# Filler matmuls on the tensor engine between the gated-mix stage and the third normalisation's transposes

A Trainium2 kernel in raw Bass, reviewed for correctness before it was run.

## The reference

~~~python
import numpy as np
import jax
import jax.numpy as jnp
def _softmax(x, axis=-1):
    return jax.nn.softmax(x, axis=axis)
def _gelu(x):
    return jax.nn.gelu(x, approximate=True)
def _silu(x):
    return jax.nn.silu(x)
def _sigmoid(x):
    return jax.nn.sigmoid(x)
def _layernorm(x, axis=-1, eps=1e-05):
    m = jnp.mean(x, axis=axis, keepdims=True)
    v = jnp.var(x, axis=axis, keepdims=True)
    return (x - m) / jnp.sqrt(v + eps)
def _scatter_add(tgt, idx, src, axis=0):
    return tgt.at[idx].add(src)
def _segment_sum(src, seg, n):
    return jax.ops.segment_sum(src, seg, n)
kernel_name = 'mk_perceiver_d1_seqx_r8_b615aa'
def setup_inputs(seed: int=0):
    np.random.seed(seed)
    _w = jnp.asarray
    def _rec_inputs():
        import jax
        import jax.numpy as jnp
        _rk = jax.random.key(seed)
        x = -0.0002928 + 1 * jax.random.normal(jax.random.fold_in(_rk, 1), (32, 32, 128), jnp.float32)
        _lenS = 32 - jax.random.randint(jax.random.fold_in(_rk, 7), (32,), 0, max(1, 32 // 4) + 1, jnp.int32)
        _lenS2 = 257 - jax.random.randint(jax.random.fold_in(_rk, 8), (32,), 0, max(1, 257 // 4) + 1, jnp.int32)
        _ctx_1024P = jax.random.normal(jax.random.fold_in(_rk, 11), (32, 16, 128), jnp.float32)
        _ctx_1024c = jax.random.dirichlet(jax.random.fold_in(_rk, 511), 0.3 * jnp.ones((16,), jnp.float32), (32, 257))
        _ctx_1024t = jnp.einsum('bsk,bkd->bsd', _ctx_1024c, _ctx_1024P)
        _ctx_1024t = _ctx_1024t * jax.lax.rsqrt(jnp.mean(jnp.square(_ctx_1024t)) + 1e-12) * 0.953939
        ctx_1024 = 4.13588e-05 + 0.999923 * (_ctx_1024t + 0.3 * jax.random.normal(jax.random.fold_in(_rk, 611), (32, 257, 128), jnp.float32))
        return (x, ctx_1024)
    x, ctx_1024 = _rec_inputs()
    def _L0_xattn_setup():
        import jax, jax.numpy as jnp
        import numpy as np
        FEATURE_DIM = 128
        NUM_HEADS = 16
        HEAD_DIM = FEATURE_DIM // NUM_HEADS
        key = jax.random.key(seed)
        ks = jax.random.split(key, 11)
        B, SQ, SKV, D = (4, 128, 256, FEATURE_DIM)
        s = 1.0 / np.sqrt(D)
        return {'query': jax.random.normal(ks[0], (B, SQ, D), jnp.float32), 'key': jax.random.normal(ks[1], (B, SKV, D), jnp.float32), 'value': jax.random.normal(ks[2], (B, SKV, D), jnp.float32), 'wq': jax.random.normal(ks[3], (D, D), jnp.float32) * s, 'bq': jnp.zeros((D,), jnp.float32), 'wk': jax.random.normal(ks[4], (D, D), jnp.float32) * s, 'bk': jnp.zeros((D,), jnp.float32), 'wv': jax.random.normal(ks[5], (D, D), jnp.float32) * s, 'bv': jnp.zeros((D,), jnp.float32), 'wo': jax.random.normal(ks[6], (D, D), jnp.float32) * s, 'bo': jnp.zeros((D,), jnp.float32)}
    _L0_xattn_all = _L0_xattn_setup()
    _L0_xattn_in = {k: v for k, v in _L0_xattn_all.items() if k in ('wq', 'bq', 'wk', 'bk', 'wv', 'bv', 'wo', 'bo')}
    del _L0_xattn_all
    def _L0_attn_setup():
        import jax, jax.numpy as jnp
        import numpy as np
        B_, T_, D_ = (8, 512, 128)
        def _reference_tuple_inner(u, WA, WB, WAf, WBf, w1, w2, b, Wc):
            bsz, seq_len, _ = u.shape
            xf = jnp.concatenate([u[:, :1], jnp.einsum('btd,ed->bte', u[:, 1:], WB)], axis=1)
            xb = jnp.concatenate([jnp.einsum('btd,ed->bte', u[:, 1:], WBf), u[:, -1:]], axis=1)
            gamma = jax.nn.sigmoid(xf @ w1.T + xb @ w2.T + b)
            y = gamma * (xf + xb) + (1.0 - gamma) * u
            final_output = jax.nn.sigmoid(y @ Wc.T).reshape(bsz, seq_len)
            return (y, gamma, final_output)
        key = jax.random.key(seed)
        ks = jax.random.split(key, 9)
        s = 1.0 / np.sqrt(D_)
        return {'u': jax.random.normal(ks[0], (B_, T_, D_), dtype=jnp.float32), 'WA': jax.random.uniform(ks[1], (D_, D_), jnp.float32, -s, s), 'WB': jax.random.uniform(ks[2], (D_, D_), jnp.float32, -s, s), 'WAf': jax.random.uniform(ks[3], (D_, D_), jnp.float32, -s, s), 'WBf': jax.random.uniform(ks[4], (D_, D_), jnp.float32, -s, s), 'w1': jax.random.uniform(ks[5], (1, D_), jnp.float32, -s, s), 'w2': jax.random.uniform(ks[6], (1, D_), jnp.float32, -s, s), 'b': jnp.zeros((1,), dtype=jnp.float32), 'Wc': jax.random.uniform(ks[7], (1, D_), jnp.float32, -s, s)}
    _L0_attn_all = _L0_attn_setup()
    _L0_attn_in = {k: v for k, v in _L0_attn_all.items() if k in ('WA', 'WB', 'WAf', 'WBf', 'w1', 'w2', 'b', 'Wc')}
    del _L0_attn_all
    def _L0_ffn_setup():
        import jax, jax.numpy as jnp
        import numpy as np
        E = 8
        TOPK = 2
        D = 128
        F = 512
        B, S = (2, 64)
        def _gmm(x, W, expert_onehot):
            return jnp.einsum('te,td,edf->tf', expert_onehot, x, W)
        key = jax.random.key(seed)
        k1, k2, k3, k4, k5 = jax.random.split(key, 5)
        scale_d = 1.0 / np.sqrt(D)
        scale_f = 1.0 / np.sqrt(F)
        return {'inputs': jax.random.normal(k1, (B, S, D), jnp.float32), 'gate_kernel': jax.random.normal(k2, (D, E), jnp.float32) * scale_d, 'w0': jax.random.normal(k3, (E, D, F), jnp.float32) * scale_d, 'w1': jax.random.normal(k4, (E, D, F), jnp.float32) * scale_d, 'wo': jax.random.normal(k5, (E, F, D), jnp.float32) * scale_f}
    _L0_ffn_all = _L0_ffn_setup()
    _L0_ffn_in = {k: v for k, v in _L0_ffn_all.items() if k in ('gate_kernel', 'w0', 'w1', 'wo')}
    del _L0_ffn_all
    return {'x': x, 'ctx_1024': ctx_1024, 'L0_xattn_wq': _L0_xattn_in['wq'], 'L0_xattn_bq': _L0_xattn_in['bq'], 'L0_xattn_wk': _L0_xattn_in['wk'], 'L0_xattn_bk': _L0_xattn_in['bk'], 'L0_xattn_wv': _L0_xattn_in['wv'], 'L0_xattn_bv': _L0_xattn_in['bv'], 'L0_xattn_wo': _L0_xattn_in['wo'], 'L0_xattn_bo': _L0_xattn_in['bo'], 'L0_attn_WA': _L0_attn_in['WA'], 'L0_attn_WB': _L0_attn_in['WB'], 'L0_attn_WAf': _L0_attn_in['WAf'], 'L0_attn_WBf': _L0_attn_in['WBf'], 'L0_attn_w1': _L0_attn_in['w1'], 'L0_attn_w2': _L0_attn_in['w2'], 'L0_attn_b': _L0_attn_in['b'], 'L0_attn_Wc': _L0_attn_in['Wc'], 'L0_ffn_gate_kernel': _L0_ffn_in['gate_kernel'], 'L0_ffn_w0': _L0_ffn_in['w0'], 'L0_ffn_w1': _L0_ffn_in['w1'], 'L0_ffn_wo': _L0_ffn_in['wo']}
def reference(x, ctx_1024, L0_xattn_wq, L0_xattn_bq, L0_xattn_wk, L0_xattn_bk, L0_xattn_wv, L0_xattn_bv, L0_xattn_wo, L0_xattn_bo, L0_attn_WA, L0_attn_WB, L0_attn_WAf, L0_attn_WBf, L0_attn_w1, L0_attn_w2, L0_attn_b, L0_attn_Wc, L0_ffn_gate_kernel, L0_ffn_w0, L0_ffn_w1, L0_ffn_wo):
    import jax
    import jax.numpy as jnp
    def _L0_xattn_ref(query, key, value, wq, bq, wk, bk, wv, bv, wo, bo):
        import jax, jax.numpy as jnp
        import numpy as np
        FEATURE_DIM = 128
        NUM_HEADS = 16
        HEAD_DIM = FEATURE_DIM // NUM_HEADS
        B, SQ, D = query.shape
        H, HD = (NUM_HEADS, HEAD_DIM)
        q = (query @ wq.T + bq).reshape(B, SQ, H, HD).transpose(0, 2, 1, 3)
        k = (key @ wk.T + bk).reshape(B, -1, H, HD).transpose(0, 2, 1, 3)
        v = (value @ wv.T + bv).reshape(B, -1, H, HD).transpose(0, 2, 1, 3)
        scores = jnp.einsum('bhqd,bhkd->bhqk', q, k) / jnp.sqrt(jnp.asarray(HD, q.dtype))
        attn = jax.nn.softmax(scores, axis=-1)
        ctx = jnp.einsum('bhqk,bhkd->bhqd', attn, v)
        ctx = ctx.transpose(0, 2, 1, 3).reshape(B, SQ, D)
        return ctx @ wo.T + bo
    def _L0_attn_ref(u, WA, WB, WAf, WBf, w1, w2, b, Wc):
        import jax, jax.numpy as jnp
        import numpy as np
        B_, T_, D_ = (8, 512, 128)
        def _reference_tuple_inner(u, WA, WB, WAf, WBf, w1, w2, b, Wc):
            bsz, seq_len, _ = u.shape
            xf = jnp.concatenate([u[:, :1], jnp.einsum('btd,ed->bte', u[:, 1:], WB)], axis=1)
            xb = jnp.concatenate([jnp.einsum('btd,ed->bte', u[:, 1:], WBf), u[:, -1:]], axis=1)
            gamma = jax.nn.sigmoid(xf @ w1.T + xb @ w2.T + b)
            y = gamma * (xf + xb) + (1.0 - gamma) * u
            final_output = jax.nn.sigmoid(y @ Wc.T).reshape(bsz, seq_len)
            return (y, gamma, final_output)
        return _reference_tuple_inner(u, WA, WB, WAf, WBf, w1, w2, b, Wc)[0]
    def _L0_ffn_ref(inputs, gate_kernel, w0, w1, wo):
        import jax, jax.numpy as jnp
        import numpy as np
        E = 8
        TOPK = 2
        D = 128
        F = 512
        B, S = (2, 64)
        def _gmm(x, W, expert_onehot):
            return jnp.einsum('te,td,edf->tf', expert_onehot, x, W)
        dtype = inputs.dtype
        gate_logits = jnp.einsum('bsd,de->bse', inputs, gate_kernel)
        weights, selected_experts = jax.lax.top_k(gate_logits, TOPK)
        weights = jax.nn.softmax(weights.astype(jnp.float32), axis=-1).astype(dtype)
        inputs_2d = jnp.reshape(inputs, (-1, D))
        flat_sel = jnp.ravel(selected_experts)
        sort_idx = jnp.argsort(flat_sel)
        rep = jnp.repeat(inputs_2d, TOPK, axis=0)
        sorted_hidden = jnp.take(rep, sort_idx, axis=0)
        T = flat_sel.shape[0]
        group_sizes = jnp.zeros((E,), jnp.int32).at[flat_sel].add(1)
        expert_ids = jnp.repeat(jnp.arange(E), group_sizes, total_repeat_length=T)
        onehot = jax.nn.one_hot(expert_ids, E, dtype=dtype)
        layer_1 = _gmm(sorted_hidden, w0, onehot)
        layer_2 = _gmm(sorted_hidden, w1, onehot)
        intermediate = jax.nn.silu(layer_1) * layer_2
        layer_3 = _gmm(intermediate, wo, onehot)
        unsort = jnp.take(layer_3, jnp.argsort(sort_idx), axis=0)
        combined = unsort * jnp.ravel(weights)[:, None]
        out = jnp.sum(combined.reshape(-1, TOPK, D), axis=1)
        return out.reshape(inputs.shape).astype(dtype)
    x = x + _L0_xattn_ref(_layernorm(x, axis=-1), ctx_1024, ctx_1024, L0_xattn_wq, L0_xattn_bq, L0_xattn_wk, L0_xattn_bk, L0_xattn_wv, L0_xattn_bv, L0_xattn_wo, L0_xattn_bo)
    x = x + _L0_attn_ref(_layernorm(x, axis=-1), L0_attn_WA, L0_attn_WB, L0_attn_WAf, L0_attn_WBf, L0_attn_w1, L0_attn_w2, L0_attn_b, L0_attn_Wc)
    x = x + _L0_ffn_ref(_layernorm(x, axis=-1), L0_ffn_gate_kernel, L0_ffn_w0, L0_ffn_w1, L0_ffn_wo)
    return x
_drawn_inputs = setup_inputs
def setup_inputs(seed=0):
    import zlib
    import numpy as np
    out = dict(_drawn_inputs(seed))
    spreads = {'L0_xattn_bq': (0.0, 0.1),
     'L0_xattn_bk': (0.0, 0.1),
     'L0_xattn_bv': (0.0, 0.1),
     'L0_xattn_bo': (0.0, 0.1)}
    factors = {}
    for name, (base, spread) in spreads.items():
        noise = np.random.default_rng([zlib.crc32(name.encode()), seed]).standard_normal(out[name].shape)
        drawn = base * np.exp(spread * noise) if base else spread * noise
        out[name] = jnp.asarray(drawn.astype(out[name].dtype))
    for name, factor in factors.items():
        out[name] = (out[name] * factor).astype(out[name].dtype)
    return out
~~~

## The kernel before

This version passed the check below.

Parts that the change does not touch are left out, as marked.

~~~python
from contextlib import ExitStack
import concourse.bass as bass
from concourse import mybir
F32 = mybir.dt.float32
F32R = mybir.dt.float32r
BF16 = mybir.dt.bfloat16
I32 = mybir.dt.int32
U32 = mybir.dt.uint32
ALU = mybir.AluOpType
ACT = mybir.ActivationFunctionType
AX = mybir.AxisListType
B, SQ, D = 32, 32, 128
SKV = 257
SKP = 258
HF = D // 2
KEYS = 256
H, HD = 16, 8
G, J = 4, 4
TOK = B * SQ
NT = TOK // 128
BPT = 128 // SQ
E, F, FC = 8, 512, 4
HALF = TOK // 2
HT = NT // 2
TOPK = 2
SLOT_TILES = (TOPK * TOK + E * 127) // 128
SLOT_BUFS = 4
TABLE_ROWS = TOPK * TOK
ROW = D + 2
EPS = 1e-5
Q_SCALE = float(HD) ** -0.5
W_Q0, W_Q1, W_K, W_V, W_O, W_B, W_BF = (slice(n * D, (n + 1) * D) for n in range(7))
V_BQ0, V_BQ1, V_BK, V_BV, V_W1, V_W2, V_B = (slice(n, n + 1) for n in range(7))
def build(nc, x, ctx_keys, ctx_last, weights, vectors, rows, gate, w01, wo, out):
    with ExitStack() as stack:
        def sb(name, shape, dt=F32):
            return stack.enter_context(nc.sbuf_tensor(name, shape, dt))
        def sem(name):
            return stack.enter_context(nc.semaphore(name))
# ... lines 40 to 126 left out
        table = nc.dram_tensor("table", (TABLE_ROWS + 1, ROW), F32).ap()
        bank = [stack.enter_context(nc.psum_tensor(f"bank{n}", [128, 512], F32)) for n in range(8)]
# ... lines 129 to 410 left out
                    act.wait_ge(max_ready, G * BPT * i + (G * k + g + 1))
                    act.activation(p_sb[p][:, g, :], s_bank[g][:, 0:SKV], ACT.Exp, bias=neg_max[p][:, g:g + 1],
                                   accum_out=sum_last[:, 0, bass.ds(BPT * i + k, 1), g]
                                   ).then_inc(probs_ready, 1)
            def turned(i, k, first=False):
                act.wait_ge(pt_done, 2 * BPT * i + 2 * (k + 1))
                if not (first and k < 2):
                    act.wait_ge(pv_done, BPT * i + (k - 1))
                act.activation(pt_sb[k % 2][:, 1, :], pt_bank[1][:], ACT.Copy).then_inc(pt1_ready, 1)
            def group(i, first=False, last=False):
                for k in range(BPT):
                    if first and k == 0:
                        keys_values(i, 0, True)
                        act.wait_ge(last_in, 16)
                        act.activation(last_rep[:], last_sb[:].unsqueeze(2).to_broadcast([128, B, SQ]), ACT.Copy
                                       ).then_inc(last_rep_ready, 1)
                        keys_values(i, 1, True)
                        last_values()
                    softmax(i, k, first)
                    if k < 2:
                        keys_values(i, k + 2, first)
                    elif not last:
                        keys_values(i + 1, k - 2)
                    turned(i, k, first)
            group(0, first=True)
            with act.Fori(1, B // BPT - 1) as i:
                group(i)
            group(B // BPT - 1, last=True)
            for n in range(2):
                act.wait_ge(att_turned, n + 1)
                act.activation(att_ft[:, half(n)], bank[n][:], ACT.Identity, bias=vec_sb[:, V_BV]).then_inc(att_ft_ready, 1)
            normalise(2, x1_tok, norm_tok)
            features(2, bank[4])
            for n in range(2):
                act.wait_ge(mix_done, 2 * n + 1)
                act.activation(xf_ft[:, half_batches(n), 1:SQ], bank[n][:].rearrange("p (b q) -> p b q", q=SQ)[:, :, 1:SQ],
                               ACT.Copy).then_inc(xf_ready, 1)
            for n in range(2):
                act.wait_ge(mix_turned, n + 1)
                for m in range(2):
                    gate_columns = bank[(6, 4)[n] + m][:, 0:2 * (D + 1)].rearrange("p (t c) -> p t c", c=D + 1)[:, :, D]
                    last = act.activation(gamma[:, HT * n + 2 * m:HT * n + 2 * m + 2], gate_columns, ACT.Sigmoid,
                                          bias=vec_sb[:, V_B])
                last.then_inc(gamma_ready, 1)
            normalise(3, x2_tok, rows_tok[:, :, 0, 0:D])
            features(3, bank[0])
            act.wait_ge(top_ready, 2)
            for c in range(TOPK):
                act.activation(rows_tok[:, :, c, D], top_d[:], ACT.Sigmoid,
                               scale=1.0 - 2.0 * c).then_inc(top_w_ready, 1)
            act.activation(table_loader[:], minus_half[:, 0:1], ACT.Silu)
            def slot_features(s):
                act.wait_ge(slot_turned, s + 1)
                if s >= 2:
                    act.wait_ge(up_half_done, s - 1)
                act.activation(slot_ft[s % 2][:], bank[7][:, 0:128], ACT.Copy).then_inc(slot_ft_ready, 1)
            slot_features(0)
            for s in range(SLOT_TILES):
                if s + 1 < SLOT_TILES:
                    slot_features(s + 1)
                act.wait_ge(gate_half_done, s + 1)
                if s >= 2:
                    act.wait_ge(hid_ready, s - 1)
                act.activation(silu_sb[s % 2][:], bank[s % 2][:], ACT.Silu).then_inc(silu_ready, 1)
        @block.tensor
        def _(pe):
            def keep_clock_up(products):
                for _ in range(products):
                    pe.matmul(bank[6][:], ident[:], w_sb[:, 0:512], start=True, stop=True)
            def turn(nth, n, src, dst):
                pe.wait_ge(normed[n], nth)
                for t in range(HT):
                    last = pe.transpose(dst[:, tile(t)], src[:, HT * n + t, :], ident[:])
                last.then_inc(norm_turned, 1)
            pe.wait_ge(last_in, 16)
            pe.wait_ge(w_in, 16)
            pe.matmul(kv_bank[:, 0:B], w_sb[:, W_K], last_sb[:], start=True, stop=True).then_inc(kl_done, 1)
            def keys_values(i, k, first=False):
                if first and k == 0:
                    pe.wait_ge(kl_ready, 1)
                else:
                    pe.wait_ge(k_ready, BPT * i + k)
                    pe.wait_ge(v_ready, BPT * i + k)
                pe.wait_ge(ctx_in[k], 16 * i + 16)
                pe.matmul(kv_bank[:, 0:KEYS], w_sb[:, W_K], ctx_sb[k][:], start=True, stop=True)
                for t in range(2):
                    last = pe.matmul(kv_bank[:, KEYS + 128 * t:KEYS + 128 * (t + 1)], ctx_sb[k][:, tile(t)],
                                     w_sb[:, W_V], start=True, stop=True)
                last.then_inc(kv_done, 1)
            def scores(i, k, first=False):
                pe.wait_ge(k_split_ready, BPT * i + (k + 1))
                pe.wait_ge(k_last_ready, BPT * i + (k + 1))
                pe.wait_ge(qbd_ready, BPT * i + (k + 1))
                for g in range(G):
                    if first and k == 0:
                        if g == 0:
                            pe.wait_ge(q_ready, 2)
                    else:
                        pe.wait_ge(probs_ready, G * BPT * i + (G * (k - 1) + g + 1))
                    half, heads = g // 2, slice(J * (g % 2), J * (g % 2 + 1))
                    for part in range(2):
                        last = pe.matmul(s_bank[g][:, 0:SKP],
                                         qbd_sb[k % 2][:, 2 * part + half, heads, :].rearrange("p h q -> p (h q)"),
                                         k_split[k % 2][:, half, :], start=(part == 0), stop=(part == 1))
                    last.then_inc(scores_done, 1)
            def turn_probs(i, k, first=False):
                pe.wait_ge(probs_ready, G * BPT * i + G * (k + 1))
                if first and k == 0:
                    pe.wait_ge(v_last_ready, 2)
                for t in range(2):
                    if not (first and k == 0):
                        pe.wait_ge((pt0_ready, pt1_ready)[t], BPT * i + k)
                    for g in range(G):
                        last = pe.transpose(pt_bank[t][:, tile(g)], p_sb[k % 2][:, g, tile(t)], ident[:])
                    last.then_inc(pt_done, 1)
            def weigh_values(i, k, first=False):
                pe.wait_ge(v_ready, BPT * i + (k + 1))
                pe.wait_ge(pt0_ready, BPT * i + (k + 1))
                pe.wait_ge(pt1_ready, BPT * i + (k + 1))
                if not (first and k == 0):
                    pe.wait_ge(o_taken, BPT * i + k)
                for g in range(G):
                    for t in range(2):
                        last = pe.matmul(o_bank[:, tile(g)], pt_sb[k % 2][:, t, tile(g)], v_sb[k][:, t, :],
                                         start=(t == 0), stop=(t == 1))
                last.then_inc(pv_done, 1)
            def group(i, first=False, last=False):
                for k in range(BPT):
                    more = not (last and k == BPT - 1)
                    after = (i, k + 1) if k < BPT - 1 else (i + 1, 0)
                    turn_probs(i, k, first)
                    if more:
                        scores(*after)
                    if k == 0:
                        keys_values(i, 3)
                    elif not last:
                        keys_values(i + 1, k - 1)
                    weigh_values(i, k, first)
            keys_values(0, 0, True)
            pe.wait_ge(consts_ready, 1)
            for n in range(2):
                turn(1, n, norm_tok, bank[4 + n])
            for n in range(2):
                pe.wait_ge(norm_ft_ready[n], 1)
                for h in range(2):
                    pe.matmul(bank[2 * n + h][:], w_sb[:, (W_Q0, W_Q1)[h]], norm_ft[:, half(n)],
                              start=True, stop=True).then_inc(q_done, 1)
            keys_values(0, 1)
            pe.wait_ge(last_rep_ready, 1)
            for t in range(NT):
                last = pe.matmul(bank[(7, 5)[t // HT]][:, tile(t % HT)],
                                 last_rep[:, BPT * t:BPT * (t + 1), :].rearrange("p b q -> p (b q)"),
                                 w_sb[:, W_V], start=True, stop=True)
                if t % HT == HT - 1:
                    last.then_inc(v_last_done, 1)
            scores(0, 0, True)
            keys_values(0, 2)
            group(0, first=True)
            with pe.Fori(1, B // BPT - 1) as i:
                group(i)
            group(B // BPT - 1, last=True)
            pe.wait_ge(att_ready, 1)
            def turn_att(t):
                return pe.transpose(bank[t // HT][:, tile(t % HT)], att_tok[:, t, :], ident[:])
            def output_product(n):
                pe.wait_ge(att_ft_ready, n + 1)
                for t in range(HT):
                    last = pe.matmul(bank[2 + n][:, tile(t)], att_ft[:, tile(HT * n + t)], w_sb[:, W_O],
                                     start=True, stop=True)
                last.then_inc(wo_done, 1)
            for t in range(HT):
                last = turn_att(t)
            last.then_inc(att_turned, 1)
            for t in range(HT, NT - 1):
                turn_att(t)
            output_product(0)
            pe.wait_ge(last_att_ready, 1)
            turn_att(NT - 1).then_inc(att_turned, 1)
            output_product(1)
            keep_clock_up(3)
            for n in range(2):
                turn(2, n, norm_tok, bank[4 + n])
            for n in range(2):
                pe.wait_ge(norm_ft_ready[n], 2)
                for m in range(2):
                    pe.matmul(bank[2 * m + n][:], w_sb[:, (W_B, W_BF)[m]], norm_ft[:, half(n)],
                              start=True, stop=True).then_inc(mix_done, 1)
            pe.wait_ge(turn_gate_ready, 1)
            for n in range(2):
                pe.wait_ge(xf_ready, n + 1)
                pe.wait_ge(xb_ready, n + 1)
                pe.wait_ge(edges_ready, n + 1)
                for t in range(HT):
                    b = slice(BPT * (HT * n + t), BPT * (HT * n + t + 1))
                    tokens = (xf_ft[:, b, :].rearrange("p b q -> p (b q)"), xb_ft[:, b, :].rearrange("p b q -> p (b q)"),
                              norm_ft[:, tile(HT * n + t)])
                    for m in range(3):
                        last = pe.matmul(mixed(n, t), tokens[m], turn_gate[m][:], start=(m == 0), stop=(m == 2))
                last.then_inc(mix_turned, 1)
            pe.wait_ge(gate_in, 16)
            for n in range(2):
                turn(3, n, rows_tok[:, :, 0, 0:D], bank[n])
            for n in range(2):
                pe.wait_ge(norm_ft_ready[n], 3)
                for t in range(HT):
                    last = pe.matmul(bank[2 + n][:, E * t:E * (t + 1)], norm_ft[:, tile(HT * n + t)], gate_sb[:],
                                     start=True, stop=True)
                last.then_inc(logits_done, 1)
            pe.wait_ge(chosen_ready, 1)
            pe.wait_ge(consts_ready, 10)
            pe.matmul(bank[6][:, 0:NT * E], before[:], chosen[:].rearrange("p t e -> p (t e)"),
                      start=True, stop=False, skip_group_check=True)
            for t in range(1, NT):
                last = pe.matmul(bank[6][:, t * E:NT * E], ones[:],
                                 chosen[:, 0:NT - t, :].rearrange("p t e -> p (t e)"),
                                 start=False, stop=(t == NT - 1), skip_group_check=True)
            last.then_inc(ranks_done, 1)
            for t in range(NT):
                last = pe.matmul(bank[7][:, 128:128 + E], ones[:], chosen[:, t, :], start=(t == 0),
                                 stop=(t == NT - 1))
            last.then_inc(ranks_done, 1)
            for n in range(TOPK * NT):
                if n % NT == 0:
                    pe.wait_ge(at_slot_ready, n // NT + 1)
                for part in range(2):
                    last = pe.matmul(bank[5][:, 0:SLOT_TILES], at_slot[:, n, :], row_in_tile[:, part, n, :],
                                     start=(n == 0 and part == 0), stop=(n == TOPK * NT - 1 and part == 1))
            last.then_inc(slot_row_done, 1)
            def turn_slots(s):
                pe.wait_ge(slot_in[s % SLOT_BUFS], slot_loads(s))
                if s >= 1:
                    pe.wait_ge(slot_ft_ready, s)
                pe.transpose(bank[7][:, 0:128], slot_sb[s % SLOT_BUFS][:, 0:D], ident[:]).then_inc(slot_turned, 1)
            def half_hidden(s, m):
                if m == 0:
                    pe.wait_ge(slot_ft_ready, s + 1)
                if s >= 2:
                    pe.wait_ge((silu_ready, hid_ready)[m], s - 1)
                pe.matmul(bank[2 * m + s % 2][:], slot_ft[s % 2][:],
                          w01_sb[:, bass.ds(expert[s], 1), m, :].rearrange("p e f -> p (e f)"),
                          start=True, stop=True).then_inc((gate_half_done, up_half_done)[m], 1)
            def turn_hidden(s):
                pe.wait_ge(hid_ready, s + 1)
                if s >= 1:
                    pe.wait_ge(hid_ft_ready, s)
                for c in range(FC):
                    last = pe.transpose(bank[4][:, tile(c)], hid_sb[s % 2][:, tile(c)], ident[:])
                last.then_inc(hid_turned, 1)
            def project(s):
                pe.wait_ge(hid_ft_ready, s + 1)
                if s >= 1:
                    pe.wait_ge(y_ready, s)
                for c in range(FC):
                    last = pe.matmul(bank[5][:, 0:D], hid_ft[s % 2][:, c, :],
                                     wo_sb[:, bass.ds(expert[s], 1), c, :].rearrange("p e d -> p (e d)"),
                                     start=(c == 0), stop=(c == FC - 1))
                last.then_inc(y_done, 1)
            pe.wait_ge(tile_expert_ready, 1)
            pe.wait_ge(expert_in, 32 * E)
            expert = {}
            def load_expert(s):
                expert[s] = pe.value_load(tile_expert[0:1, s:s + 1], min_val=0, max_val=E - 1)
            load_expert(0)
            turn_slots(0)
            for s in range(SLOT_TILES):
                half_hidden(s, 0)
                if s + 1 < SLOT_TILES:
                    load_expert(s + 1)
                if s >= 1:
                    turn_hidden(s - 1)
                if s + 1 < SLOT_TILES:
                    turn_slots(s + 1)
                half_hidden(s, 1)
                if s >= 1:
                    project(s - 1)
            turn_hidden(SLOT_TILES - 1)
            project(SLOT_TILES - 1)
        @block.vector
        def _(dve):
            steps = [0]
            def own(ins):
                steps[0] += 1
                ins.then_inc(dve_step, 1)
                dve.wait_ge(dve_step, steps[0])
            def statistics(n, src):
                for t in range(HT * n, HT * (n + 1)):
                    last = dve.bn_stats(stats[:, t, :], src[:, t, :])
                own(last)
                for t in range(HT * n, HT * (n + 1)):
                    last = dve.bn_aggr(mean_var[:, t, :], stats[:, t, :])
                own(last)
                if n == 0:
                    dve.tensor_scalar(minus_mean[:], mean_var[:, 0:HT, 0], -1.0, None, ALU.mult)
                dve.tensor_scalar(var_eps[:, half_tiles(n)], mean_var[:, half_tiles(n), 1], EPS, None, ALU.add
                                  ).then_inc(var_ready, 1)
            def normalise(nth, src, dst):
                dve.wait_ge(rstd_ready, nth)
                for t in range(HT, NT):
                    last = dve.tensor_scalar(dst[:, t, :], src[:, t, :], mean_var[:, t, 0:1],
                                             rstd[:, t:t + 1], ALU.subtract, ALU.mult)
                last.then_inc(normed[1], 1)
            def features(nth, src_bank):
                dve.wait_ge(norm_turned, 2 * nth)
                dve.tensor_copy(norm_ft[:, half(1)], src_bank[:]).then_inc(norm_ft_ready[1], 1)
            for n in range(2):
                dve.wait_ge(x_in[n], 16)
                statistics(n, x_tok)
            normalise(1, x_tok, norm_tok)
            dve.wait_ge(kl_ready, 1)
            halves = [(slice(HF * h, HF * (h + 1)), slice(HF * (1 - h), HF * (2 - h))) for h in range(2)]
            dve.tensor_copy(k_last_split[:, :, :, 1], k_last[:].unsqueeze(1).to_broadcast([128, 2, B]))
            for h, (same, _) in enumerate(halves):
                last = dve.tensor_copy(k_last_split[same, h, :, 0], k_last[same, :])
            own(last)
            for h, (same, other) in enumerate(halves):
                last = dve.tensor_tensor(k_last_split[other, h, :, 0], k_last[same, :],
                                         k_last_split[same, h, :, 0], ALU.subtract)
            last.then_inc(kl_split_ready, 1)
            features(1, bank[5])
            def queries():
                dve.wait_ge(vec_in, 16)
                for n in range(2):
                    for h in range(2):
                        dve.wait_ge(q_done, 1 + 2 * n + h)
                        last = dve.tensor_scalar(q_twice[:, h, half(n)], bank[2 * n + h][:],
                                                 vec_sb[:, (V_BQ0, V_BQ1)[h]], Q_SCALE, ALU.add, ALU.mult)
                    last.then_inc(q_ready, 1)
            def split_keys(i, k, first=False):
                p = k % 2
                dve.wait_ge(k_ready, BPT * i + (k + 1))
                if not (first and k < 2):
                    dve.wait_ge(scores_done, G * BPT * i + G * (k - 1))
                for h, (same, _) in enumerate(halves):
                    last = dve.tensor_copy(k_split[p][same, h, 0:KEYS], k_sb[p][same, :])
                last.then_inc(k_high_ready, 1)
                dve.wait_ge(k_high_ready, BPT * i + (k + 1))
                for h, (same, other) in enumerate(halves):
                    last = dve.tensor_tensor(k_split[p][other, h, 0:KEYS], k_sb[p][same, :], k_split[p][same, h, 0:KEYS],
                                             ALU.subtract)
                last.then_inc(k_split_ready, 1)
            def maxima(i, k, groups=range(G)):
                for g in groups:
                    dve.wait_ge(scores_done, G * BPT * i + (G * k + g + 1))
                    dve.tensor_reduce(neg_max[k % 2][:, g:g + 1], s_bank[g][:, 0:SKV], AX.X, ALU.max,
                                      negate=True).then_inc(max_ready, 1)
            def turned(i, k, first=False):
                dve.wait_ge(pt_done, 2 * BPT * i + (2 * k + 1))
                if not (first and k < 2):
                    dve.wait_ge(pv_done, BPT * i + (k - 1))
                dve.tensor_copy(pt_sb[k % 2][:, 0, :], pt_bank[0][:]).then_inc(pt0_ready, 1)
            def take_output(i, k):
                dve.wait_ge(pv_done, BPT * i + (k + 1))
                for j in range(J):
                    src = diagonal(o_bank, j)
                    dst = att_tok[SQ * k:SQ * (k + 1), bass.ds(i, 1), :].rearrange(
                        "p t (g j d) -> p (t g) j d", g=G, j=J)[:, :, j, :]
                    last = dve.tensor_copy(dst, src)
                last.then_inc(o_taken, 1)
            def diagonal(tensor, j):
                ap = tensor[SQ * j:SQ * (j + 1), HD * j:HD * (j + 1)].copy()
                (row, p), (one, d) = ap.ap
                return bass.AP(ap.tensor, ap.offset, [[row, p], [128 + J * HD, G], [one, d]])
            def spread_sums(t, js, ks):
                for j in js:
                    for k in ks:
                        src = sum_last[SQ * j:SQ * (j + 1), :, BPT * t.start:BPT * t.stop, :].rearrange(
                            "p s (t k) g -> p s t k g", k=BPT)[:, :, :, k, :]
                        dst = sum_last_tok[SQ * k:SQ * (k + 1), :, t, :].rearrange(
                            "p s t (g j) -> p s t g j", j=J)[:, :, :, :, j]
                        copy = dve.tensor_copy(dst, src)
                return copy
            earlier_tiles, last_tile = slice(0, NT - 1), slice(NT - 1, NT)
            def group(i, first=False, last=False):
                for k in range(BPT):
                    if first and k == 0:
                        split_keys(0, 0, True)
                        queries()
                        maxima(0, 0)
                        split_keys(0, 1, True)
                    more = not (last and k == BPT - 1)
                    after = (i, k + 1) if k < BPT - 1 else (i + 1, 0)
                    ahead = 1 if more and not (last and k > 0) else 0
                    if ahead:
                        maxima(*after, range(0, ahead))
                    turned(i, k, first)
                    if more:
                        maxima(*after, range(ahead, G))
                    if k < 2:
                        split_keys(i, k + 2, first)
                    elif not last:
                        split_keys(i + 1, k - 2)
                    if last and k == 2:
                        dve.wait_ge(sums_spread, 1)
                        dve.reciprocal(r_sum[:, earlier_tiles, :], sum_last_tok[:, 0, earlier_tiles, :]
                                       ).then_inc(sums_ready, 1)
                    if last and k == 3:
                        dve.wait_ge(last_kept, B - 2)
                        spread_sums(last_tile, range(J), (0, 1))
                    take_output(i, k)
                    if last and k < 2:
                        if k == 0:
# ... lines 812 to 938 left out
def kernel(**inputs):
# ... lines 940 to 945 left out
    arrays = {
# ... lines 947 to 951 left out
        "vectors": np.stack([np.tile(bq[0:HF], 2), np.tile(bq[HF:D], 2), a["L0_xattn_bk"], a["L0_xattn_bv"], a["L0_attn_w1"][0], a["L0_attn_w2"][0],
# ... lines 953 to 960 left out
    args = [nc.dram_tensor(name, v.shape, mybir.dt.from_np(v.dtype), kind="ExternalInput").ap()
            for name, v in arrays.items()]
    out = nc.dram_tensor("out", (TOK, D), F32, kind="ExternalOutput").ap()
# ... lines 964 to 967 left out
~~~

## The change

After the gated-mix products the tensor engine has nothing to do until the third normalisation's rows are ready, and an idle array falls back to its slow clock. The change issues four throwaway 512-column products there with the existing `keep_clock_up` helper, as is already done before the second normalisation's transposes. The following transposes, gate logits and rank products should then start on a fast clock. The products' results are never used.

~~~diff
--- before.py
+++ after.py
@@ -607,8 +607,9 @@
                     for m in range(3):
                         last = pe.matmul(mixed(n, t), tokens[m], turn_gate[m][:], start=(m == 0), stop=(m == 2))
                 last.then_inc(mix_turned, 1)
             pe.wait_ge(gate_in, 16)
+            keep_clock_up(4)
             for n in range(2):
                 turn(3, n, rows_tok[:, :, 0, 0:D], bank[n])
             for n in range(2):
                 pe.wait_ge(norm_ft_ready[n], 3)
~~~

## The check

The check is the build for the chip, then a run in the instruction-level simulator with its race detector on. The run must end, and the outputs must be finite and agree with the reference within bounds. The ways it can end:

A. it passes
B. a data race: two accesses to the same memory (SBUF, PSUM or DRAM) that nothing orders, a PSUM bank conflict among them
C. a semaphore race: a wait that different increments can meet, or an increment or clear that is not ordered with a wait and can change what the wait sees
D. deadlock or hang: instructions wait on each other for ever, whether the build finds the cycle, the simulator stops, or the run times out
E. NaN or inf turns up in an output or on the way
F. wrong values: finite, but they differ from the reference by more than the check allows
G. a read of memory that was never written or still holds another tile's data, or an access out of bounds
H. the build refuses the kernel: no space, an operand or instruction that the hardware rules do not allow, or a check of the builder such as low-precision accumulation
I. the chip stops the program with an error

## The review, before the run

The change adds four matmuls, `pe.matmul(bank[6][:], ident[:], w_sb[:, 0:512], start=True, stop=True)`. They come after the last `mix_turned` increment and `pe.wait_ge(gate_in, 16)`, and before `turn(3, ...)`.

**Bank 6 (highest risk).** The question is who still holds bank 6 at this point.
- ScalarE's gate code reads `bank[(6, 4)[n] + m][:, 0:2 * (D + 1)]`. So `mixed(0, t)` lies in banks 6 and 7, and `mixed(1, t)` in banks 4 and 5.
- Bank 6 therefore holds tiles 0 and 1 of the first half in columns 0 to 257. Columns 128 and 257 are the gate logits, and the rest is the mixed value.
- ScalarE reads it after `act.wait_ge(mix_turned, n + 1)`, in the Sigmoid that writes `gamma`.
- The other 128 columns of each tile must also be evacuated from PSUM to form `x2_tok`. GpSimd and DMA cannot read PSUM, so VectorE or ScalarE must read them. That code is not shown, but it can only follow `gamma_ready`.

**What orders those reads before the new writes.** After the half-0 mix products, the tensor engine passes these waits:
- `xf_ready` 2, `xb_ready` 2 and `edges_ready` 2, before the half-1 products;
- `gate_in` 16, a weight load.

ScalarE raises both `xf_ready` counts in a loop that finishes before its first `mix_turned` wait. They therefore say nothing about the Sigmoid. `xb_ready` and `edges_ready` announce inputs of the mix and have no reason to follow a read of its result. `gate_in` is a DMA count. No wait on `gamma_ready` or on the evacuation stands before `keep_clock_up(4)`.

The first wait that would cover the readers is inside `turn(3, ...)`: `pe.wait_ge(normed[n], nth)` with nth = 3. The third normalisation reads `x2_tok`, so it follows the evacuation. The filler is placed in front of that wait.

**Working it out.** Half 0 increments `mix_turned` to 1. PE then issues 12 half-1 matmuls of about 129 columns, followed at once by the filler. Meanwhile ScalarE must wake, run Sigmoids on banks 6 and 7 and raise `gamma_ready`, and only then can the mixed value be combined. The filler overwrites all 512 columns on all 128 partitions, including columns 0 to 257. This is an unordered write after read against ScalarE, and against the evacuating engine as well. By the Trainium skill's PSUM page, a TensorE write and a ScalarE or VectorE read in one bank and quadrant at once is also a collision. If the filler lands first, gamma and y for tiles 0 and 1 come from weight columns, which would be wrong values. A detector that follows ordering reports the pair whichever lands first.

**The older call.** `keep_clock_up(3)` runs before the mix writes bank 6, and that version passed. It gives no cover to the new place, where bank 6 holds live data.

**Found safe.**
- Semaphores: the filler has no `then_inc`, so no count moves and no new wait can deadlock.
- - Operands: `ident` and `w_sb[:, 0:512]` are written and used earlier, and both are finite.
- Shape: 512 fp32 columns fill one bank exactly, and the same instruction already builds.
- Accumulation: every filler uses `start=True`. The later rank product on bank 6 also begins with `start=True`, in program order on the same engine, so filler results do not leak into it.
- Banks 0 to 5 and 7 are not touched.

The least trusted place is the new call's position relative to the readers of `mixed(0, ...)`. One escape is left-out code that raises half 1's `xb_ready` or `edges_ready` after bank 6 has been drained. That would serialise the two halves, and nothing shown suggests it.

Chances: A 4%, B 90%, C 1%, D 0.5%, E 0.5%, F 3%, G 0.5%, H 0.25%, I 0.25%.

Forecast: B.

## The result

The version failed with a data race.

~~~text
PsumBankConflict: PSUM bank conflict (core 0): PE WRITE(bank6) and the earlier Activation READ(bank6) both use PSUM bank 6, partitions 0-31, and nothing orders them: the earlier instruction is Activation instruction #244 and engine PE is only synchronized with Activation instructions through #243. Two engines may not access one 2048-byte PSUM bank within the same 32-partition quadrant at the same time, reads included and whether or not their bytes overlap (here partitions 0-127 on Activation and 0-127 on PE): the bank is one single-ported RAM per partition and the hardware does not arbitrate. On trn2 the NEFF runs to completion and NRT reports TRAINIUM_NC_ERROR_TYPE_PSUM_COLLISION (NRT_EXEC_COMPLETED_WITH_ERR, code 1004), a colliding read can return corrupted data and a colliding Activation or DVE write is mostly dropped; measured for every pairing of a PE write, an Activation read or write and a DVE read or write in one block, clean across quadrants and across banks. Order the two with a semaphore wait, or put them on different banks. (neuron-cc's scheduler fences such pairs, in a pass concourse does not run; Tile serializes the accesses to each PSUM bank.)
Prior Instruction I-1039 : ACT Activation wait:S[mix_turned]>=1 out=[dt.float32@gamma_set:[[8, 128], [1, 2]]] in=[dt.float32@bank6_set+128:[[512, 128], [129, 2]], dt.float32@vec_sb_set+6:[[7, 128], [1, 1]], 1, 0] func=ActivationFunctionType.Sigmoid 
Current Instruction I-1876 :  PE Matmult wait:S[gate_in]>=16 out=[dt.float32@bank6_set:[[512, 128], [1, 512]]] in=[dt.float32@w_sb_set:[[896, 128], [1, 512]], dt.float32@ident_set:[[128, 128], [1, 128]]] start_tensor_calc=True stop_tensor_calc=True tile_size=(128, 128) tile_position=(0, 0) 
~~~

## The repair

A later version passed the same check. Against the failing version:

~~~diff
--- before.py
+++ after.py
@@ -468,21 +468,21 @@
             for s in range(SLOT_TILES):
                 if s + 1 < SLOT_TILES:
                     slot_features(s + 1)
                 act.wait_ge(gate_half_done, s + 1)
                 if s >= 2:
                     act.wait_ge(hid_ready, s - 1)
                 act.activation(silu_sb[s % 2][:], bank[s % 2][:], ACT.Silu).then_inc(silu_ready, 1)
         @block.tensor
         def _(pe):
-            def keep_clock_up(products):
+            def keep_clock_up(products, free_bank):
                 for _ in range(products):
-                    pe.matmul(bank[6][:], ident[:], w_sb[:, 0:512], start=True, stop=True)
+                    pe.matmul(free_bank[:], ident[:], w_sb[:, 0:512], start=True, stop=True)
             def turn(nth, n, src, dst):
                 pe.wait_ge(normed[n], nth)
                 for t in range(HT):
                     last = pe.transpose(dst[:, tile(t)], src[:, HT * n + t, :], ident[:])
                 last.then_inc(norm_turned, 1)
             pe.wait_ge(last_in, 16)
             pe.wait_ge(w_in, 16)
             pe.matmul(kv_bank[:, 0:B], w_sb[:, W_K], last_sb[:], start=True, stop=True).then_inc(kl_done, 1)
             def keys_values(i, k, first=False):
@@ -581,19 +581,19 @@
             for t in range(HT):
                 last = turn_att(t)
             last.then_inc(att_turned, 1)
             for t in range(HT, NT - 1):
                 turn_att(t)
             output_product(0)
             pe.wait_ge(last_att_ready, 1)
             turn_att(NT - 1).then_inc(att_turned, 1)
             output_product(1)
-            keep_clock_up(3)
+            keep_clock_up(3, bank[6])
             for n in range(2):
                 turn(2, n, norm_tok, bank[4 + n])
             for n in range(2):
                 pe.wait_ge(norm_ft_ready[n], 2)
                 for m in range(2):
                     pe.matmul(bank[2 * m + n][:], w_sb[:, (W_B, W_BF)[m]], norm_ft[:, half(n)],
                               start=True, stop=True).then_inc(mix_done, 1)
             pe.wait_ge(turn_gate_ready, 1)
             for n in range(2):
@@ -602,19 +602,19 @@
                 pe.wait_ge(edges_ready, n + 1)
                 for t in range(HT):
                     b = slice(BPT * (HT * n + t), BPT * (HT * n + t + 1))
                     tokens = (xf_ft[:, b, :].rearrange("p b q -> p (b q)"), xb_ft[:, b, :].rearrange("p b q -> p (b q)"),
                               norm_ft[:, tile(HT * n + t)])
                     for m in range(3):
                         last = pe.matmul(mixed(n, t), tokens[m], turn_gate[m][:], start=(m == 0), stop=(m == 2))
                 last.then_inc(mix_turned, 1)
             pe.wait_ge(gate_in, 16)
-            keep_clock_up(4)
+            keep_clock_up(3, bank[3])
             for n in range(2):
                 turn(3, n, rows_tok[:, :, 0, 0:D], bank[n])
             for n in range(2):
                 pe.wait_ge(norm_ft_ready[n], 3)
                 for t in range(HT):
                     last = pe.matmul(bank[2 + n][:, E * t:E * (t + 1)], norm_ft[:, tile(HT * n + t)], gate_sb[:],
                                      start=True, stop=True)
                 last.then_inc(logits_done, 1)
             pe.wait_ge(chosen_ready, 1)
~~~

## Why

The fault is the new line `keep_clock_up(4)`. At that time the helper always wrote `bank[6]`, through `pe.matmul(bank[6][:], ident[:], w_sb[:, 0:512], start=True, stop=True)`. At the new place bank 6 still has a reader that nothing orders before the write.

**The reader.** ScalarE's gate loop takes `bank[(6, 4)[n] + m]`. For n = 0, m = 0 this is bank 6, columns 128 and 257. The prior instruction in the message is that one: Sigmoid, input `bank6_set+128:[[512, 128], [129, 2]]`, with `wait:S[mix_turned]>=1`. That wait orders the read after the half-0 mix products. It does nothing in the other direction.

**The writer.** The current instruction is a PE matmul onto all 512 columns of bank 6, with `w_sb` and `ident` as operands and the fused `S[gate_in]>=16`. It is the first filler product.

**Why nothing orders them.** Counting PE's waits after the half-0 increment of `mix_turned`:
- n = 1 of the mix loop waits for `xf_ready`, `xb_ready` and `edges_ready` at 2.
- Then comes `pe.wait_ge(gate_in, 16)`, a load.

On ScalarE the activation just before the first Sigmoid is the n = 1 copy into `xf_ft`, which raises `xf_ready` to 2. This fits the message: PE is synchronised "through #243", and the reader is #244, one instruction later. That #243 is this copy is read from code order; the message does not name it.

The wait that covers the reader comes too late. `turn(3, ...)` opens with `pe.wait_ge(normed[n], nth)`, and the third normalisation reads `x2_tok`, which depends on `gamma`. The filler stands before it. The old call `keep_clock_up(3)` does not meet this reader, because it runs before the mix products write bank 6; the version with it alone passed.

**The repair.** Two changes do the work together: the helper takes `free_bank` and writes it, and the new call becomes `keep_clock_up(3, bank[3])`. Bank 3 was last written by the mix product with m = 1, n = 1 (`bank[2 * m + n]`). PE waits for `xb_ready` 2 before the half-1 mix products, so a reader of bank 3 that raises `xb_ready` is finished by then.

The code that raises `xb_ready` is left out. That it reads `bank[2 + n]` follows by analogy with the `xf_ft` copy, which reads `bank[n]`, and the passing run agrees. The next writer of bank 3 is PE itself: the logits for n = 1 go to `bank[2 + n]` with `start=True`, in program order.

This is a cure and not a silencing. The filler no longer touches the memory being read, and the passing run reports no unordered reader of the bank it uses instead.

**Lines unrelated to the fault.** `keep_clock_up(3, bank[6])` is the old call with its bank spelled out. The drop from four products to three does not matter, since the first product already conflicts.

**Not settled.** The other 128 columns of each tile in bank 6 are also read by some engine in left-out code. The run stops at the first conflict, so it does not show whether that read was unordered too. A wait on `gamma_ready` before the filler would cover the reported Sigmoid, but perhaps not that second reader (not run). No run shows whether the filler would in fact have landed before the Sigmoid and changed values.

## On a chip

It can do harm on a chip: the Trainium skill's page "PSUM — Partial Sum Buffer" says that a TensorE write and a ScalarE read in one bank and quadrant at once raise `PSUM_COLLISION` (status 1004) and that the colliding read mostly returns wrong data. By the code, a filler that lands wholly before the Sigmoid would also replace the gate columns with weight columns. Whether the two would meet in time on a given run is not shown.

## The review in hindsight

The review was right in letter and cause. The deciding step was to map `bank[(6, 4)[n] + m]` to a live ScalarE read of bank 6, then to list every PE wait between the half-0 mix products and the filler and ask which instruction raises each count.

Its sentence "ScalarE raises both `xf_ready` counts in a loop that finishes before its first `mix_turned` wait" matches the tool's gap between #243 and #244. It also placed the covering wait correctly, inside `turn(3, ...)` behind the filler, and explained why the earlier call at another place proved nothing about this one.

It named a second reader of bank 6, the evacuating engine, as a further conflict. The run neither confirms nor refutes that, and the review said that this code was not shown. Its claim that the evacuation "can only follow `gamma_ready`" is stronger than the printed code shows, since the mixed columns could be copied out before gamma is formed; the forecast did not need it.

## What to carry to other kernels

Filler work with an unused result is still a write, so its destination needs the same ordering against earlier readers as any other write. When a helper with a fixed scratch bank is called at a new place, list who last wrote that bank, who still reads it, and which wait already passed by the calling engine follows those reads. A wait on an earlier instruction of the reading engine does not cover the next one. If no passed wait covers the readers, look for a bank whose readers are already covered, as the repair does, and check also that nothing later still needs that bank's contents.
